# A change to a kernel

A Trainium2 kernel in raw Bass. Each change is traced through the code before it is run; then its result is given, and at the end why.

## The inputs

From the reference program:

~~~python
kernel_name = 'mk_gnn_preln_d4_gnn_r32_1e4fd7'
~~~

The reference program's inputs, by name, type and shape:

~~~text
x: float32 [3125, 256]
src: int32 [50000]
dst: int32 [50000]
edge_attr_64: float32 [50000, 64]
edge_weight: float32 [50000]
L1_gnn_Wq: float32 [256, 256]
L1_gnn_bq: float32 [256]
L1_gnn_Wk: float32 [256, 256]
L1_gnn_bk: float32 [256]
L1_gnn_Wv: float32 [256, 256]
L1_gnn_bv: float32 [256]
L1_gnn_We: float32 [256, 64]
L1_gnn_Wskip: float32 [256, 256]
L1_gnn_bskip: float32 [256]
L2_gnn_W0: float32 [256, 256]
L2_gnn_att_src0: float32 [1, 8, 32]
L2_gnn_att_dst0: float32 [1, 8, 32]
L2_gnn_b0: float32 [256]
L2_gnn_W1: float32 [64, 256]
L2_gnn_att_src1: float32 [1, 1, 64]
L2_gnn_att_dst1: float32 [1, 1, 64]
L2_gnn_b1: float32 [64]
L3_gnn_W: float32 [256, 256]
L3_gnn_W_e: float32 [64, 256]
L3_gnn_att_src: float32 [8, 32]
L3_gnn_att_dst: float32 [8, 32]
L3_gnn_att_edge: float32 [8, 32]
L3_gnn_bias: float32 [256]
L3_gnn_gamma: float32 [256]
L3_gnn_beta: float32 [256]
~~~

## The kernel

This version passes the check below. Parts that the changes do not touch are left out, as marked.

~~~python
from contextlib import ExitStack, contextmanager
import math
import numpy as np
import concourse.bass as bass
from concourse import mybir
F32 = mybir.dt.float32
I32 = mybir.dt.int32
ALU = mybir.AluOpType
ACT = mybir.ActivationFunctionType
AX = mybir.AxisListType
P = 125
N = 3125
NT = N // P
E = 50000
ET = E // P
D = 256
ED = 64
H = 8
C = D // H
ROT = 256
SLOT = 128
# ... lines 22 to 25 left out
SKIP = float(1 << 20)
UB = 2
LEVELS = 7
TWO_PI_HI = 6.28125
TWO_PI_LO = 2 * math.pi - TWO_PI_HI
PI = 3.1415925
class Tally:
    def __init__(self, eng, sem, base=0):
        self.eng, self.sem, self.base, self.n = eng, sem, base, 0
    def up(self, ins):
        ins.then_inc(self.sem, 1)
        self.n += 1
    def then(self, ins):
        self.up(ins)
        self.eng.wait_ge(self.sem, self.base + self.n)
@contextmanager
def phase(nc):
    with ExitStack() as ph:
        taken = []
        def take(name):
            taken.append(nc.alloc_semaphore(name))
            return taken[-1]
        ph.sem = take
        yield ph
        nc.clear_and_free_semaphores(taken)
        nc.all_engine_barrier()
def peeled(eng, count, body):
    body(0)
    with eng.Fori(1, count) as i:
        body(i)
def pool_wait(pool, sem, value):
    pool.wait_ge(sem, value)
    pool.nop(nofuse=True)
def constants_phase(nc, con):
    with phase(nc) as ph:
        ii = ph.enter_context(nc.sbuf_tensor("c_iota_i", [128, 256], I32))
        pi = ph.enter_context(nc.sbuf_tensor("c_part_i", [128, 1], I32))
        made = ph.sem("c_made")
        dv = ph.sem("c_dve")
        with nc.Block() as block:
            @block.gpsimd
            def _(pool):
                pool.iota(ii[:], [[1, 256]], base=0, channel_multiplier=0).then_inc(made, 1)
                pool.iota(pi[:], [[1, 1]], base=0, channel_multiplier=1).then_inc(made, 1)
            @block.vector
            def _(dve):
                c = Tally(dve, dv)
                c.up(dve.memset(con["ones"][:], 1.0))
                dve.wait_ge(made, 2)
                c.up(dve.tensor_copy(con["iota"][:], ii[:]))
                c.then(dve.tensor_copy(con["part"][:, 0:1], pi[:]))
                c.up(dve.tensor_scalar(con["part"][:, 1:2], con["part"][:, 0:1], 128.0, None, ALU.add))
                c.up(dve.tensor_scalar(con["iota1"][:], con["iota"][:, 0:128], 1.0, None, ALU.add))
                c.up(dve.tensor_scalar(con["ident"][:], con["iota"][:, 0:128], con["part"][:, 0:1], None, ALU.is_equal))
                c.then(dve.tensor_scalar(con["after"][:], con["iota"][:, 0:128], con["part"][:, 0:1], None, ALU.is_gt))
def rotation_list_phase(nc, con, w_e, src_e, dst_e, rlist):
    with phase(nc) as ph:
        sb = lambda n, s, d=F32: ph.enter_context(nc.sbuf_tensor(n, s, d))
        sem = lambda n: ph.sem(n)
        ident, after, ones = con["ident"], con["after"], con["ones"]
        srcf, dstf, w = sb("l0_src", [P, ET]), sb("l0_dst", [P, ET]), sb("l0_w", [P, ET])
        srci, dsti = sb("l0_srci", [P, ET], I32), sb("l0_dsti", [P, ET], I32)
        ti = sb("l0_ti", [P, ET], I32)
        ta, tb, tc, act_, ev, ver, rolei = (sb(f"l0_{n}", [P, ET]) for n in ("ta", "tb", "tc", "active", "event", "ver", "rolei"))
        pos = sb("l0_pos", [P, ET], I32)
# ... lines 91 to 94 left out
        istage = sb("l0_istage", [P, 2, 4], I32)
        psq = ph.enter_context(nc.psum_tensor("l0_psq", [128, 512], F32))
        psc = ph.enter_context(nc.psum_tensor("l0_psc", [128, 512], F32))
        (loaded, padset, filled, dv, angles, waves, versions, offsets, counted, placed, payset, staged) = (
            sem(f"l0_{n}") for n in ("loaded", "padset", "filled", "dve", "angles", "waves", "versions", "offsets",
                                     "counted", "placed", "payset", "staged"))
        scattered = [sem(f"l0_scattered{g}") for g in range(2)]
        with nc.Block() as block:
            @block.sync
            def _(sp):
                sp.dma_start(srci[:], src_e).then_inc(loaded, 16)
                sp.dma_start(dsti[:], dst_e).then_inc(loaded, 16)
                sp.dma_start(w[:], w_e).then_inc(loaded, 16)
                sp.wait_ge(padset, 2)
                sp.dma_start(rlist.rearrange("(p n) f -> p (n f)", p=128),
                             pad[:].rearrange("p n f -> p (n f)")).then_inc(filled, 16)
            @block.scalar
            def _(act):
                act.wait_ge(angles, 2)
                act.activation(pay[:, :, SIN], tb[:], ACT.Sin).then_inc(waves, 1)
                act.activation(pay[:, :, COS], tc[:], ACT.Sin).then_inc(waves, 1)
            @block.tensor
            def _(pe):
                pe.wait_ge(versions, 1)
                pe.matmul(psc[0:1, 0:ET], ones[0:P, 0:1], ver[:], start=True, stop=True).then_inc(counted, 1)
                pe.matmul(psq[0:P, 0:ET], after[0:P, 0:P], ver[:], start=True, stop=False)
                pe.wait_ge(offsets, 1)
                pe.matmul(psq[0:P, 0:ET], ones[0:1, 0:P], off[:], start=False, stop=True).then_inc(counted, 1)
# ... lines 123 to 185 left out
            def _(pool):
# ... lines 187 to 192 left out
                def body(i):
                    for g in range(2):
                        if not isinstance(i, int):
                            pool_wait(pool, scattered[g], i * 64)
                        at = (i * 2 + g) * 4
                        pool.tensor_copy(pstage[:, g], pay[:, bass.ds(at, 4), :]).then_inc(staged, 1)
                        pool.tensor_copy(istage[:, g], pos[:, bass.ds(at, 4)]).then_inc(staged, 1)
                        pool_wait(pool, staged, i * 4 + g * 2 + 2)
# ... lines 201 to 208 left out
def rotation_phase(nc, con, rlist, MT):
    with phase(nc) as ph:
        sb = lambda n, s, d=F32: ph.enter_context(nc.sbuf_tensor(n, s, d))
        sem = lambda n: ph.sem(n)
        ident, after, ones, iota, iota1, part = (con[k] for k in ("ident", "after", "ones", "iota", "iota1", "part"))
# ... lines 214 to 221 left out
        last = sb("r_last", [128, UB, 256])
        owt = sb("r_owt", [128, UB, 2, 128])
        ft, ub = sb("r_ft", [128, UB, 2, 128]), sb("r_ub", [128, UB, 256])
        M = sb("r_M", [128, 2, 256])
        ps_w = [ph.enter_context(nc.psum_tensor(f"r_psw{u}", [128, 512], F32)) for u in U]
        ps_n = [ph.enter_context(nc.psum_tensor(f"r_psn{u}", [128, 512], F32)) for u in U]
        ps_a = [ph.enter_context(nc.psum_tensor(f"r_psa{u}", [128, 512], F32)) for u in U]
        ps_m = [ph.enter_context(nc.psum_tensor(f"r_psm{u}", [128, 512], F32)) for u in U]
        dv = sem("r_dve")
        loaded, writes, rows, lset, built, uset, level, evac, fset, fsub, vset, vcp, mset, applied = (
            [sem(f"r_{n}{u}") for u in U] for n in ("loaded", "writes", "rows", "lset", "built", "uset", "level", "evac",
                                                    "fset", "fsub", "vset", "vcp", "mset", "applied"))
        minit, tset = sem("r_minit"), sem("r_tset")
        def count(eng):
            return eng.value_load(con["iterations"][0:1, 0:1], min_val=2, max_val=LIST_BLOCKS // UB)
        with nc.Block() as block:
            @block.sync
            def _(sp):
                def body(i):
                    for u in U:
                        if not isinstance(i, int):
                            sp.wait_ge(built[u], i)
                        row = (i * UB + u) * SLOT
                        sp.dma_start(cur[:, u, :], rlist[bass.ds(row + 1, SLOT), :]).then_inc(loaded[u], 16)
                        sp.dma_start(prev[:, u, :], rlist[bass.ds(row, SLOT), :]).then_inc(loaded[u], 16)
                peeled(sp, count(sp), body)
# ... lines 248 to 301 left out
                def body(i):
                    c = Tally(dve, dv, start + i * per[0])
                    for u in U:
                        build(c, i, u)
                    for u in U:
                        apply(c, i, u)
                    assert per[0] in (0, c.n) or i == 0
                    per[0] = c.n
# ... lines 310 to 329 left out
            def _(pool):
                def body(i):
                    for u in U:
                        if not isinstance(i, int):
                            pool_wait(pool, fset[u], i)
                        pool.tensor_copy(neu[:, u, 128:256], ident[:]).then_inc(lset[u], 1)
                peeled(pool, count(pool), body)
            @block.tensor
            def _(pe):
                def body(i):
# ... lines 340 to 346 left out
                    for k in range(LEVELS):
                        for u in U:
# ... lines 349 to 352 left out
                            mm = pe.matmul(z, ident[:], n[:, 128:256], start=False, stop=True)
                            if k < LEVELS - 1:
                                pe.matmul(ps_n[u][:, 0:128], n[:, 256:384], n[:, 0:128], start=True, stop=True)
                                mm = pe.matmul(ps_n[u][:, 256:384], n[:, 0:128], n[:, 256:384], start=True, stop=True)
                            mm.then_inc(level[u], 1)
                    for u in U:
                        pe.wait_ge(evac[u], (i + 1) * (LEVELS + 1))
                        for h in range(2):
                            mm = pe.matmul(ps_a[u][:, h * 128:h * 128 + 128], gat[:, u, 0, h * 128:h * 128 + 128], neu[:, u, 128:256],
                                           start=True, stop=True)
                        mm.then_inc(fset[u], 1)
                    for u in U:
# ... lines 365 to 371 left out
                        for h in range(2):
                            mm = pe.matmul(ps_a[u][:, 256:512], ft[:, u, h, :], M[:, h, :], start=(h == 0), stop=(h == 1))
                        mm.then_inc(vset[u], 1)
                        pe.wait_ge(vcp[u], i + 1)
                        for h in range(2):
                            mm = pe.matmul(ps_m[u][:, h * 256:h * 256 + 256], last[:, u, h * 128:h * 128 + 128], ub[:, u, :],
# ... lines 378 to 382 left out
                for a in range(2):
                    for b in range(2):
                        mm = pe.transpose(ps_w[0][:, a * 256 + b * 128:a * 256 + b * 128 + 128], M[:, b, a * 128:a * 128 + 128], ident[:])
                mm.then_inc(tset, 1)
USED = ET + NT - 1
CH = 16
STEPS = -(-USED // (2 * CH)) * CH * 2 - (CH if -(-USED // CH) % 2 else 0)
SQ = STEPS // 4
CT = STEPS // CH
CE = CT * P
BIG = 2.0 ** 90
AW = 272
G = 4
EPS = 1e-5
def graph_phase(nc, con, g, src2, dst2, dst_e, live):
    with phase(nc) as ph:
        sb = lambda n, s, d=F32: ph.enter_context(nc.sbuf_tensor(n, s, d))
        sem = lambda n: ph.sem(n)
        ident, ones, part = con["ident"], con["ones"], con["part"]
        B = NT - 1
# ... lines 403 to 413 left out
        ps_t = ph.enter_context(nc.psum_tensor("g_pst", [128, 512], F32))
        ps_c = ph.enter_context(nc.psum_tensor("g_psc", [128, 512], F32))
        ps_x = [ph.enter_context(nc.psum_tensor(f"g_psx{a}", [128, 512], F32)) for a in range(2)]
        ps_f = ph.enter_context(nc.psum_tensor("g_psf", [128, 512], F32))
        dv, iot, loaded, dset, compared, counted, kset, gathered, fset, turned, flagged, flagrow, evac = (
# ... lines 419 to 421 left out
        with nc.Block() as block:
            @block.sync
            def _(sp):
                sp.dma_start(lasti[:], dst_e[P - 1:P, :].to_broadcast([B, ET])).then_inc(loaded, 16)
                sp.wait_ge(lived, 1)
                body = live[1:1 + STEPS * P].rearrange("(j p e) -> p j e", j=4, e=P)
                sp.dma_start(body, lv[:]).then_inc(written, 16)
                ends = bass.AP(live.tensor, live.offset, [[STEPS * P + 2, 1], [STEPS * P + 1, 2], [1, 1]])
                sp.dma_start(ends, minus[:].rearrange("a (b c) -> a b c", c=1), allow_slow_non_contiguous=True).then_inc(written, 16)
                sp.wait_ge(written, 32)
                windows = bass.AP(live.tensor, live.offset, [[CE, CH], [1, CE + 2]])
                for h in range(H):
                    sp.dma_start(dn[h:128 - H + h + 1:H, :], windows).then_inc(dset, 16)
            @block.gpsimd
            def _(pool):
                pool.iota(stepi[:], [[1, STEPS]], base=0, channel_multiplier=0).then_inc(iot, 1)
                pool.wait_ge(kset, 1)
                for j in range(4):
                    for a, table in enumerate((src2, dst2)):
                        pool.indirect_dma_start(out=got[:, a, j, :], out_offset=None, in_=table,
                                                in_offset=bass.IndirectOffsetOnAxis(ap=kidx[:, j:j + 1], axis=0)).then_inc(gathered, 16)
            @block.tensor
            def _(pe):
                pe.wait_ge(compared, 1)
                pe.matmul(ps_t[0:1, 0:STEPS], ones[0:B, 0:1], comp[:], start=True, stop=True)
                for j in range(4):
                    mm = pe.matmul(ps_c[0:SQ, j:j + 1], comp[:, j * SQ:(j + 1) * SQ], ones[0:B, 0:1], start=True, stop=True)
                mm.then_inc(counted, 1)
                pe.wait_ge(fset, 1)
                for a in range(2):
                    for j in range(4):
                        mm = pe.transpose(ps_x[a][0:P, j * SQ:(j + 1) * SQ], gf[:, a, j, :], ident[0:SQ, 0:SQ])
# ... lines 454 to 459 left out
            def _(dve):
# ... lines 461 to 512 left out
                c.up(dve.tensor_copy(g["srcs"][:], ps_x[0][0:P, 0:STEPS]))
                c.up(dve.tensor_copy(g["dstl"][:], ps_x[1][0:P, 0:STEPS]))
                dve.wait_ge(flagrow, 1)
                row = g["chunk"]
# ... lines 517 to 523 left out
def dense_phase(nc, con, layer, X, acc, ntab, weight, width, bias, tables):
    U = 5
    with phase(nc) as ph:
        sb = lambda n, s, d=F32: ph.enter_context(nc.sbuf_tensor(f"d{layer}_{n}", s, d))
        sem = lambda n: ph.sem(f"d{layer}_{n}")
# ... lines 529 to 534 left out
        ps_t = [ph.enter_context(nc.psum_tensor(f"d{layer}_pst{b}", [128, 512], F32)) for b in range(2)]
        ps_o = [ph.enter_context(nc.psum_tensor(f"d{layer}_pso{b}", [128, 512 * banks], F32)) for b in range(3)]
        dv, spread, rooted, ready, hset, tset, tcopied, mmdone, evac = (
# ... lines 538 to 540 left out
        with nc.Block() as block:
# ... lines 542 to 586 left out
            def _(act):
# ... lines 588 to 590 left out
                def body(i):
                    for u in range(U):
                        n = i * U + u
                        if not isinstance(i, int):
                            act.wait_ge(evac, n - U + 1)
                        act.activation(hn[:, u, :], X[:, bass.ds(n, 1), :].rearrange("p a d -> p (a d)"), ACT.Relu,
                                       bias=nb[:, bass.ds(n, 1)], scale=rstd[:, bass.ds(n, 1)]).then_inc(hset, 1)
                    for u in range(U):
                        n = i * U + u
                        act.wait_ge(tset, n + 1)
                        act.copy(ht[:, u], ps_t[u % 2][:, 0:2 * P].rearrange("p (a m) -> p a m", a=2)).then_inc(tcopied, 1)
                peeled(act, NT // U, body)
            @block.tensor
            def _(pe):
                def turn(i, u):
# ... lines 606 to 609 left out
                    for a in range(2):
                        mm = pe.transpose(ps_t[u % 2][:, a * P:(a + 1) * P], hn[:, u, a * 128:(a + 1) * 128], ident[0:P, 0:P])
                    mm.then_inc(tset, 1)
                def multiply(i, u):
# ... lines 614 to 617 left out
                    for lo in range(0, width, 512):
                        hi = min(width, lo + 512)
                        for a in range(2):
                            mm = pe.matmul(ps_o[u % 3][0:P, lo:hi], ht[:, u, a, :], weight[:, a, lo:hi], start=(a == 0), stop=(a == 1))
                    mm.then_inc(mmdone, 1)
                def body(i):
                    for u in range(U):
                        turn(i, u)
                        if u:
                            multiply(i, u - 1)
                    multiply(i, U - 1)
# ... lines 629 to 631 left out
                def _(sp):
                    def body(i):
                        for u in range(U):
                            n = i * U + u
                            sp.wait_ge(evac, n + 1)
                            for table, lo, hi in tables:
                                sp.dma_start(table[bass.ds(n * P, P), :], stage[:, u, lo:hi]).then_inc(stored[u], 16)
                    peeled(sp, NT // U, body)
                    for u in range(U):
                        sp.wait_ge(stored[u], 16 * stores * (NT // U))
def node_tiles(nc, eng, word_row, at):
    word = eng.value_load(word_row[0:1, bass.ds(at, 1)], min_val=0, max_val=64 ** 4 - 1)
    return [(word >> (6 * u)) & 63 for u in range(G)]
def node_tile_of(nc, t):
    return nc.s_assert_within(t, 0, NT - 1, skip_runtime_bounds_check_because="a count of NT - 1 borders")
def load_attributes(nc, sp, g, b, at, attr, attr_t, done):
    back = node_tiles(nc, sp, g["aword"], at)
    for u in range(G):
        k = nc.s_assert_within(at * G + u - back[u], 0, ET - 1,
                               skip_runtime_bounds_check_because="the staircase stays inside the edge tiles")
        sp.dma_start(attr[:, b, u, :], attr_t[:, bass.ds(k * P, P)]).then_inc(done, 16)
def one_hot(dve, con, g, out, at):
    where = g["dstl"][:, bass.ds(at, G)]
    return dve.tensor_tensor(out, con["iota"][0:P, 0:P].unsqueeze(1).to_broadcast([P, G, P]),
                             where.unsqueeze(2).to_broadcast([P, G, P]), ALU.is_equal)
def score_phase(nc, con, g, layer, alpha, selfs, by_src, ntab, attr_t, we):
    first = layer == 1
    width = D if first else H
    nwidth = {1: D, 2: 2 * H, 3: H}[layer]
    edges = layer != 2
    ROUNDS = STEPS // (2 * G)
    with phase(nc) as ph:
        sb = lambda n, s, d=F32: ph.enter_context(nc.sbuf_tensor(f"s{layer}_{n}", s, d))
        sem = lambda n: ph.sem(f"s{layer}_{n}")
        psum = lambda n, w: ph.enter_context(nc.psum_tensor(f"s{layer}_{n}", [128, w], F32))
        istage = sb("istage", [P, 2, G], I32)
        rows = sb("rows", [P, 2, G, width])
        attr = sb("attr", [ED, 2, G, P])
        hot, cold = sb("hot", [P, 2, G, P]), sb("cold", [P, 2, G, P])
        ps_h = [psum(f"psh{b}", 512) for b in range(2)]
        ps_q = [psum("psq", 1024)] * 2 if first else [psum(f"psq{b}", 512) for b in range(2)]
        ps_e = [psum(f"pse{b}", 1024) for b in range(2)] if first else None
        staged = sem("staged")
        gathered, used, attrset, hset, hturned, hcopied, eset, qset, dv = (
            [sem(f"{n}{b}") for b in range(2)] for n in ("gathered", "used", "attrset", "hset", "hturned", "hcopied", "eset", "qset", "dve"))
        with nc.Block() as block:
            @block.gpsimd
            def _(pool):
                def body(i):
                    for b in range(2):
                        if not isinstance(i, int):
                            pool_wait(pool, used[b], i)
                        pool.tensor_copy(istage[:, b], g["srcs"][:, bass.ds((i * 2 + b) * G, G)]).then_inc(staged, 1)
                        pool_wait(pool, staged, i * 2 + b + 1)
                        for u in range(G):
                            pool.indirect_dma_start(out=rows[:, b, u, :], out_offset=None, in_=by_src,
                                                    in_offset=bass.IndirectOffsetOnAxis(ap=istage[:, b, u:u + 1], axis=0)
                                                    ).then_inc(gathered[b], 16)
                peeled(pool, ROUNDS, body)
            if edges:
                @block.sync
                def _(sp):
                    def body(i):
                        for b in range(2):
                            if not isinstance(i, int):
                                sp.wait_ge(qset[b], i)
                                sp.nop(nofuse=True)
                            load_attributes(nc, sp, g, b, i * 2 + b, attr, attr_t, attrset[b])
                    peeled(sp, ROUNDS, body)
            @block.scalar
            def _(act):
                def body(i):
                    for b in range(2):
                        act.wait_ge(hturned[b], i + 1)
                        act.copy(cold[:, b].rearrange("p u e -> p (u e)"), ps_h[b][0:P, 0:G * P]).then_inc(hcopied[b], 1)
                peeled(act, ROUNDS, body)
            @block.tensor
            def _(pe):
                def turn(i, b):
                    pe.wait_ge(hset[b], i + 1)
                    for u in range(G):
                        mm = pe.transpose(ps_h[b][0:P, u * P:(u + 1) * P], hot[:, b, u, :], con["ident"][0:P, 0:P])
                    mm.then_inc(hturned[b], 1)
                def spread(i, b):
                    ts = node_tiles(nc, pe, g["tword"], i * 2 + b)
                    if edges:
                        pe.wait_ge(attrset[b], 64 * i + 64)
                    if not isinstance(i, int):
                        pe.wait_ge(used[b], i)
                    if first:
                        for u in range(G):
                            mm = pe.matmul(ps_e[b][0:P, u * D:(u + 1) * D], attr[:, b, u, :], we, start=True, stop=True)
                        mm.then_inc(eset[b], 1)
                        if b:
                            pe.wait_ge(used[0], i + 1)
                        elif not isinstance(i, int):
                            pe.wait_ge(used[1], i)
                    pe.wait_ge(hcopied[b], i + 1)
                    for u in range(G):
# ... lines 731 to 734 left out
                        mm = pe.matmul(o, cold[:, b, u, :], ntab[:, bass.ds(t, 1), 0:nwidth].rearrange("p a d -> p (a d)"),
                                       start=layer != 3, stop=True)
                    mm.then_inc(qset[b], 1)
                def body(i):
                    for b in range(2):
                        turn(i, b)
                        spread(i, b)
                peeled(pe, ROUNDS, body)
            @block.vector
            def _(dve):
                def point(i, b):
                    one_hot(dve, con, g, hot[:, b], (i * 2 + b) * G).then_inc(hset[b], 1)
                def score(i, b):
                    s = rows[:, b]
                    at = (i * 2 + b) * G
                    out = alpha[:, bass.ds(at, G), :]
                    q = ps_q[b][0:P, 0:G * nwidth].rearrange("p (u d) -> p u d", u=G)
                    dve.wait_ge(gathered[b], 64 * i + 64)
                    if first:
                        dve.wait_ge(eset[b], i + 1)
                        dve.tensor_tensor(s, s, ps_e[b][0:P, :].rearrange("p (u d) -> p u d", u=G), ALU.add).then_inc(dv[b], 1)
# ... lines 756 to 759 left out
                        dve.tensor_reduce(out, s.rearrange("p u (h c) -> p u h c", h=H), AX.X, ALU.add).then_inc(used[b], 1)
                    else:
                        dve.wait_ge(qset[b], i + 1)
                        if layer == 2:
                            dve.tensor_copy(selfs[:, bass.ds(at, G), :], q[:, :, H:]).then_inc(dv[b], 1)
                        dve.tensor_tensor(out, s, q[:, :, 0:H], ALU.add).then_inc(used[b], 1)
                def body(i, last=False):
                    for b in range(2):
                        if b == 0 or not last:
                            n, nb = (i, 1) if b == 0 else (i + 1, 0)
                            if not (isinstance(n, int) and n == 0):
                                dve.wait_ge(hturned[nb], n)
                            point(n, nb)
                        score(i, b)
# ... lines 774 to 778 left out
def softmax_phase(nc, con, g, layer, alpha, selfs):
    with_self = layer == 2
    with phase(nc) as ph:
        sb = lambda n, s, d=F32: ph.enter_context(nc.sbuf_tensor(f"m{layer}_{n}", s, d))
        sem = lambda n: ph.sem(f"m{layer}_{n}")
        ident = con["ident"]
        at = sb("at", [128, CE])
        run_w, back_w = (sb(n, [128, STEPS * H]) for n in ("run", "back"))
        run, back = run_w[:, 0:CE], back_w[:, 0:CE]
        own = sb("own", [128, CE]) if with_self else None
        row, carry, shift, init = sb("row", [1, 128]), sb("carry", [1, 128]), sb("shift", [1, 128]), sb("init", [128, 1])
        ps = [ph.enter_context(nc.psum_tensor(f"m{layer}_ps{b}", [128, 512], F32)) for b in range(4)]
        ps_r = ph.enter_context(nc.psum_tensor(f"m{layer}_psr", [128, 512], F32))
        ps_c = ph.enter_context(nc.psum_tensor(f"m{layer}_psc", [128, 512], F32))
        dv, turned, copied, ended, rowed, shifted, colled, shiftd, powered, weighed, back_t, back_c = (
            sem(n) for n in ("dve", "turned", "copied", "ended", "rowed", "shifted", "colled", "shiftd", "powered", "weighed",
                             "back_t", "back_c"))
        arrays = [(alpha, at, back_w)] + ([(selfs, own, run_w)] if with_self else [])
        by_step = lambda x: x[0:P, :].rearrange("p (s m) -> p s m", s=CT)
        groups = [(a, s0, min(4, CT - s0)) for a in range(len(arrays)) for s0 in range(0, CT, 4)]
        scale = 1.0 / math.sqrt(C) if layer == 1 else 1.0
        chains = 4
        regrouped = sem("regrouped")
        with nc.Block() as block:
            @block.tensor
            def _(pe):
                pe.wait_ge(regrouped, len(arrays))
                for n, (a, s0, k) in enumerate(groups):
                    if n >= 4:
                        pe.wait_ge(copied, n - 3)
                    for j in range(k):
                        mm = pe.transpose(ps[n % 4][:, j * P:(j + 1) * P], by_step(arrays[a][2])[:, s0 + j], ident[0:P, 0:P])
                    mm.then_inc(turned, 1)
# ... lines 812 to 818 left out
                for n, (a, s0, k) in enumerate(groups):
                    if n >= 4:
                        pe.wait_ge(back_c, n - 3)
                    for j in range(k):
                        mm = pe.transpose(ps[n % 4][0:P, j * 128:(j + 1) * 128], arrays[a][1][:, (s0 + j) * P:(s0 + j + 1) * P], ident[:])
                    mm.then_inc(back_t, 1)
            @block.scalar
            def _(act):
                for n, (a, s0, k) in enumerate(groups):
                    act.wait_ge(turned, n + 1)
                    act.mul(arrays[a][1][:, s0 * P:(s0 + k) * P], ps[n % 4][:, 0:k * P], scale).then_inc(copied, 1)
                act.wait_ge(shiftd, 1)
                act.activation(at[:], at[:], ACT.Exp).then_inc(powered, 1)
                if with_self:
                    act.activation(own[:], own[:], ACT.Exp).then_inc(powered, 1)
                for n, (a, s0, k) in enumerate(groups):
                    act.wait_ge(back_t, n + 1)
                    view = arrays[a][0][:].rearrange("p (c s) h -> p s c h", c=CH)
                    act.copy(view[:, s0:s0 + k], ps[n % 4][0:P, 0:k * 128].rearrange("p (s c h) -> p s c h", s=k, h=H)).then_inc(back_c, 1)
            @block.vector
            def _(dve):
# ... lines 840 to 844 left out
                if layer != 1:
# ... lines 846 to 848 left out
                peak = at
                if with_self:
                    c.then(dve.tensor_tensor(back[:], at[:], own[:], ALU.max))
                    peak = back
                def scan(n, out, flags, src, start, op0, op1, flip):
# ... lines 854 to 856 left out
                    c.then(dve.tensor_copy(row[:].rearrange("a (h c) -> a h c", h=H), ps_r[0:1, 0:128].rearrange("a (c h) -> a h c", h=H)))
                    fl = g["chunk"][:, 1 if flip else (2 if op0 == ALU.mult else 0)]
                    r, y = (row[:, ::-1], carry[:, ::-1]) if flip else (row[:, :], carry[:, :])
# ... lines 860 to 863 left out
                    if flip:
                        dve.tensor_copy(s3[:, 0:CH - 1], y3[:, 1:CH]).then_inc(shifted, 1)
                    else:
                        dve.tensor_copy(s3[:, 1:CH], y3[:, 0:CH - 1]).then_inc(shifted, 1)
                    dve.wait_ge(colled, n + 1)
                    c.then(dve.tensor_copy(init[:], ps_c[:, 0:1]))
                    c.then(dve.tensor_tensor_scan(o, f, s, init[:], op0, op1))
                scan(0, run, g["startf"], peak, -BIG, ALU.add, ALU.max, False)
                scan(1, back, g["endf"], run, -BIG, ALU.add, ALU.max, True)
                if with_self:
                    c.up(dve.tensor_tensor(own[:], own[:], back[:], ALU.subtract))
                c.up(dve.tensor_tensor(at[:], at[:], back[:], ALU.subtract))
                dve.wait_ge(dv, c.n)
                dve.sem_inc(shiftd, 1)
                dve.wait_ge(powered, 2 if with_self else 1)
                scan(2, run, g["keep"], at, 0.0, ALU.mult, ALU.add, False)
                scan(3, back, g["endf"], run, -BIG, ALU.add, ALU.max, True)
                if with_self:
                    c.then(dve.tensor_tensor(back[:], back[:], own[:], ALU.add))
                c.then(dve.tensor_scalar(back[:], back[:], 1e-16, None, ALU.add))
                c.then(dve.reciprocal(back[:], back[:]))
                c.up(dve.tensor_tensor(at[:], at[:], back[:], ALU.mult))
                if with_self:
                    c.then(dve.tensor_tensor(own[:], own[:], back[:], ALU.mult))
                    c.up(dve.scalar_tensor_tensor(own[:], g["endf"][:], -1.0 / BIG, own[:], ALU.mult, ALU.mult))
                dve.wait_ge(dv, c.n)
                dve.sem_inc(weighed, 1)
# ... lines 891 to 921 stand in the diff
            if first:
# ... lines 923 to 1004 stand in the diff
        sb = lambda n, s, d=F32: ph.enter_context(nc.sbuf_tensor(f"e_{n}", s, d))
        sem = lambda n: ph.sem(f"e_{n}")
        h2, neg = sb("h2", [P, U, D]), sb("neg", [P, U, D])
        ws = sb("ws", [P, NT, H])
        alone = sb("alone", [P, NT])
        dv, loaded, low, powered, done = (sem(n) for n in ("dve", "loaded", "low", "powered", "done"))
        lo = [sem(f"loaded{u}") for u in range(U)]
        with nc.Block() as block:
            @block.sync
            def _(sp):
                def body(i):
                    for u in range(U):
                        n = i * U + u
                        if not isinstance(i, int):
                            sp.wait_ge(done, n - U + 1)
                        sp.dma_start(h2[:, u, :], table[bass.ds(n * P, P), :]).then_inc(lo[u], 16)
                peeled(sp, NT // U, body)
            @block.scalar
            def _(act):
                def body(i):
                    for u in range(U):
                        act.wait_ge(low, i * U + u + 1)
                        act.activation(neg[:, u, :], neg[:, u, :], ACT.Exp).then_inc(powered, 1)
                peeled(act, NT // U, body)
            @block.vector
            def _(dve):
                c = Tally(dve, dv)
                c.then(dve.tensor_scalar(alone[:], acc[:, :, D + H], 0.5, None, ALU.is_lt))
                c.then(dve.tensor_tensor(ws[:], acc[:, :, D:D + H], alone[:].unsqueeze(2).to_broadcast([P, NT, H]), ALU.add))
                start = c.n
                PER = 3 * U
                def body(i):
                    c = Tally(dve, dv, i * PER + start)
                    for u in range(U):
                        n = i * U + u
                        z = acc[:, bass.ds(n, 1), 0:D].rearrange("p a d -> p (a d)")
                        m = h2[:, u, :]
                        dve.wait_ge(lo[u], 16 * i + 16)
                        c.then(dve.tensor_tensor(m.rearrange("p (h c) -> p h c", h=H), m.rearrange("p (h c) -> p h c", h=H),
                                                 ws[:, bass.ds(n, 1), :].rearrange("p a h -> p (a h)").unsqueeze(2).to_broadcast([P, H, C]), ALU.mult))
                        c.then(dve.tensor_tensor(m, m, bias[:], ALU.add))
                        c.then(dve.tensor_tensor(z, z, m, ALU.add))
                        if not isinstance(i, int):
                            dve.wait_ge(done, n - U + 1)
                        dve.tensor_scalar(neg[:, u, :], z, 0.0, None, ALU.min).then_inc(low, 1)
                    for u in range(U):
                        n = i * U + u
                        z = acc[:, bass.ds(n, 1), 0:D].rearrange("p a d -> p (a d)")
                        x = X[:, bass.ds(n, 1), :].rearrange("p a d -> p (a d)")
# ... lines 1054 to 1057 left out
                low2 = [ph.sem(f"e_sum{u}") for u in range(U)]
                peeled(dve, NT // U, body)
def final_phase(nc, con, X, acc, gamma, beta, out):
    U = 5
    with phase(nc) as ph:
        sb = lambda n, s, d=F32: ph.enter_context(nc.sbuf_tensor(f"f_{n}", s, d))
        sem = lambda n: ph.sem(f"f_{n}")
# ... lines 1065 to 1067 left out
        dv, spread, rooted, ready, normed, done = (sem(n) for n in ("dve", "spread", "rooted", "ready", "normed", "done"))
        stored = [sem(f"stored{u}") for u in range(U)]
        with nc.Block() as block:
            @block.vector
            def _(dve):
                with dve.Fori(0, NT) as n:
                    dve.bn_stats(st[:, bass.ds(n, 1), :].rearrange("p a s -> p (a s)"),
                                 acc[:, bass.ds(n, 1), 0:D].rearrange("p a d -> p (a d)")).then_inc(dv, 1)
# ... lines 1076 to 1089 left out
                def body(i):
                    c = Tally(dve, dv, i * 2 * U + start)
                    for u in range(U):
                        n = i * U + u
                        dve.wait_ge(normed, n + 1)
                        c.then(dve.tensor_tensor(y[:, u, :], y[:, u, :], gamma[:], ALU.mult))
                        c.then(dve.tensor_tensor(y[:, u, :], y[:, u, :], beta[:], ALU.add))
                        dve.tensor_tensor(y[:, u, :], y[:, u, :], X[:, bass.ds(n, 1), :].rearrange("p a d -> p (a d)"), ALU.add).then_inc(done, 1)
                peeled(dve, NT // U, body)
            @block.scalar
            def _(act):
# ... lines 1101 to 1103 left out
                def body(i):
                    for u in range(U):
                        n = i * U + u
                        if not isinstance(i, int):
                            act.wait_ge(stored[u], 16 * i)
                        act.activation(y[:, u, :], acc[:, bass.ds(n, 1), 0:D].rearrange("p a d -> p (a d)"), ACT.Identity,
                                       bias=nb[:, bass.ds(n, 1)], scale=rstd[:, bass.ds(n, 1)]).then_inc(normed, 1)
                peeled(act, NT // U, body)
            @block.sync
            def _(sp):
                def body(i):
                    for u in range(U):
                        n = i * U + u
                        sp.wait_ge(done, n + 1)
                        sp.dma_start(out[bass.ds(n * P, P), :], y[:, u, :]).then_inc(stored[u], 16)
                peeled(sp, NT // U, body)
                for u in range(U):
                    sp.wait_ge(stored[u], 16 * (NT // U))
def weights_phase(nc, con, a, w):
    with phase(nc) as ph:
        sb = lambda n, s, d=F32: ph.enter_context(nc.sbuf_tensor(f"w_{n}", s, d))
# ... lines 1125 to 1127 left out
        loaded, folded = ph.sem("w_loaded"), ph.sem("w_folded")
        with nc.Block() as block:
            @block.sync
            def _(sp):
                rows = lambda x: x.rearrange("(a p) n -> p a n", p=128)
                loads = [(w["l1"][:], rows(a["w1"])), (w["l2"][:, :, 0:D], rows(a["w2"])), (w["l3"][:, :, 0:D], rows(a["w3"])),
                         (w["we1"][:], a["we1"]), (wedge[:], a["we3"]), (w["x"][:], a["x"].rearrange("(n p) d -> p n d", p=P))]
                for k in ("b1", "b2", "b3", "gamma", "beta"):
                    loads.append((w[k][:], a[k].to_broadcast([P, a[k].shape[1]])))
                for k in att:
                    loads.append((att[k][:], a[k].to_broadcast([128, D])))
                for dst, src in loads:
                    sp.dma_start(dst, src).then_inc(loaded, 16)
                con["loads"] = len(loads)
# ... lines 1142 to 1155 left out
def zero_phase(nc, acc, name):
    with phase(nc) as ph:
        z = ph.sem(name)
        with nc.Block() as block:
            @block.vector
            def _(dve):
                dve.memset(acc[:], 0.0).then_inc(z, 1)
def program(nc, a, out):
    with ExitStack() as ctx:
        sb = lambda n, s, d=F32: ctx.enter_context(nc.sbuf_tensor(n, s, d))
        dram = lambda n, r, c: nc.dram_tensor(n, (r, c), F32, kind="Internal").ap()
        con = {k: sb("con_" + k, [128, n]) for k, n in
               (("ident", 128), ("iota", 256), ("iota1", 128), ("after", 128), ("ones", 128), ("part", 2))}
# ... lines 1169 to 1182 left out
        g = {"srcs": sb("g_srcs", [P, STEPS], I32), "dstl": sb("g_dstl", [P, STEPS]),
             "tword": sb("g_tword", [1, STEPS // 4], I32), "aword": sb("g_aword", [1, STEPS // 4], I32),
             "startf": sb("g_start", [128, CE]), "endf": sb("g_end", [128, CE]), "keep": sb("g_keep", [128, CE]),
             "chunk": sb("g_chunk", [1, 3, 128])}
# ... lines 1187 to 1209 left out
def kernel(**inp):
# ... lines 1211 to 1214 left out
    row = lambda x: x.reshape(1, -1)
# ... lines 1216 to 1237 left out
~~~

## The check

Each version is built for the chip and then run in the instruction-level simulator with its race detector on. The run must end, and the outputs must be finite and agree with the reference within bounds. A version can fail by a data race, a semaphore race, a deadlock, NaN or inf, wrong values, a read of memory that it has not written, or a refusal by the build. The simulator fills memory that was never written with NaN and refuses most reads of bytes that still belong to an earlier tile.

## Change 1, to the kernel above

~~~diff
--- before.py
+++ after.py
@@ -891,31 +891,32 @@
 def message_phase(nc, con, g, layer, acc, weights, selfs, table, attr_t, we):
     first, with_self = layer == 1, layer == 2
     mw = D + H + 1 if with_self else D
+    pitch = 512 if with_self else D
+    B = 4
+    ROUNDS = STEPS // (B * G)
     with phase(nc) as ph:
         sb = lambda n, s, d=F32: ph.enter_context(nc.sbuf_tensor(f"a{layer}_{n}", s, d))
         sem = lambda n: ph.sem(f"a{layer}_{n}")
-        istage = sb("istage", [P, 2, G], I32)
-        rows = sb("rows", [P, 2, G, D])
-        msg = sb("msg", [P, 2, G, mw])
-        hot = sb("hot", [P, 2, G, P])
-        attr = sb("attr", [ED, 2, G, P])
-        ps_o = [ph.enter_context(nc.psum_tensor(f"a{layer}_pso{u}", [128, 512], F32)) for u in range(G)]
-        ps_e = [ph.enter_context(nc.psum_tensor(f"a{layer}_pse{b}", [128, 1024], F32)) for b in range(2)]
-        staged, edone, setup = sem("staged"), sem("edone"), sem("setup")
-        gathered, used, oset, aset, eset, hset, mset, summed, added = (
-            [sem(f"{n}{b}") for b in range(2)] for n in ("gathered", "used", "oset", "aset", "eset", "hset", "mset", "summed", "added"))
-        ROUNDS = STEPS // (2 * G)
+        istage = sb("istage", [P, B, G], I32)
+        msg = sb("msg", [P, B, G, mw])
+        away, hot = sb("away", [P, 2, G, P]), sb("hot", [P, B, G, P])
+        attr = sb("attr", [ED, B, G, P]) if first else None
+        ps_o = [ph.enter_context(nc.psum_tensor(f"a{layer}_pso{s}", [128, G * pitch], F32)) for s in range(2)]
+        ps_e = [ph.enter_context(nc.psum_tensor(f"a{layer}_pse{s}", [128, G * D], F32)) for s in range(2)] if first else None
+        staged, edone, setup, added, distant = sem("staged"), sem("edone"), sem("setup"), sem("added"), sem("distant")
+        gathered, oset, aset, eset, hset, mset, summed = (
+            [sem(f"{n}{b}") for b in range(B)] for n in ("gathered", "oset", "aset", "eset", "hset", "mset", "summed"))
         with nc.Block() as block:
             @block.gpsimd
             def _(pool):
                 def body(i):
-                    for b in range(2):
+                    for b in range(B):
                         if not isinstance(i, int):
-                            pool_wait(pool, used[b], i)
-                        pool.tensor_copy(istage[:, b], g["srcs"][:, bass.ds((i * 2 + b) * G, G)]).then_inc(staged, 1)
-                        pool_wait(pool, staged, i * 2 + b + 1)
+                            pool_wait(pool, summed[b], i)
+                        pool.tensor_copy(istage[:, b], g["srcs"][:, bass.ds((i * B + b) * G, G)]).then_inc(staged, 1)
+                        pool_wait(pool, staged, i * B + b + 1)
                         for u in range(G):
-                            pool.indirect_dma_start(out=rows[:, b, u, :], out_offset=None, in_=table,
+                            pool.indirect_dma_start(out=msg[:, b, u, 0:D], out_offset=None, in_=table,
                                                     in_offset=bass.IndirectOffsetOnAxis(ap=istage[:, b, u:u + 1], axis=0)
                                                     ).then_inc(gathered[b], 16)
                 peeled(pool, ROUNDS, body)
@@ -923,82 +924,99 @@
                 @block.sync
                 def _(sp):
                     def body(i):
-                        for b in range(2):
+                        for b in range(B):
                             if not isinstance(i, int):
                                 sp.wait_ge(eset[b], i)
                                 sp.nop(nofuse=True)
-                            load_attributes(nc, sp, g, b, i * 2 + b, attr, attr_t, aset[b])
+                            load_attributes(nc, sp, g, b, i * B + b, attr, attr_t, aset[b])
                     peeled(sp, ROUNDS, body)
-            if with_self:
-                @block.scalar
-                def _(act):
-                    act.wait_ge(setup, 1)
-                    def body(i):
-                        for b in range(2):
-                            if not isinstance(i, int):
-                                act.wait_ge(summed[b], i)
-                            act.copy(msg[:, b, :, D:D + H], selfs[:, bass.ds((i * 2 + b) * G, G), :]).then_inc(oset[b], 1)
-                    peeled(act, ROUNDS, body)
+            @block.scalar
+            def _(act):
+                def body(i):
+                    for b in range(B):
+                        n = i * B + b
+                        if not isinstance(i, int):
+                            act.wait_ge(summed[b], i)
+                        if with_self:
+                            act.copy(msg[:, b, :, D:D + H], selfs[:, bass.ds(n * G, G), :]).then_inc(oset[b], 1)
+                        if b >= 2:
+                            act.wait_ge(hset[b - 2], i + 1)
+                        elif not isinstance(i, int):
+                            act.wait_ge(hset[b + 2], i)
+                        for u in range(G):
+                            act.activation(away[:, b % 2, u, :], con["iota"][0:P, 0:P], ACT.Abs, scale=-1.0,
+                                           bias=g["dstl"][:, bass.ds(n * G + u, 1)]).then_inc(distant, 1)
+                        act.wait_ge(distant, (n + 1) * G)
+                        act.activation(hot[:, b], away[:, b % 2], ACT.Relu, scale=-1.0, bias=con["ones"][0:P, 0:1]).then_inc(hset[b], 1)
+                peeled(act, ROUNDS, body)
             @block.vector
             def _(dve):
                 def message(i, b):
-                    at = (i * 2 + b) * G
-                    if not isinstance(i, int):
-                        dve.wait_ge(summed[b], i)
-                    one_hot(dve, con, g, hot[:, b], at).then_inc(hset[b], 1)
-                    dve.wait_ge(gathered[b], 64 * i + 64)
-                    v = rows[:, b]
+                    n = i * B + b
+                    v = msg[:, b, :, 0:D]
+                    dve.wait_ge(gathered[b], 16 * G * i + 16 * G)
                     if first:
                         dve.wait_ge(eset[b], i + 1)
-                        dve.tensor_tensor(v, v, ps_e[b][0:P, :].rearrange("p (u d) -> p u d", u=G), ALU.add).then_inc(edone, 1)
-                        dve.wait_ge(edone, 2 * i + b + 1)
-                    dve.tensor_tensor(msg[:, b, :, 0:D].rearrange("p u (h c) -> p u h c", h=H), v.rearrange("p u (h c) -> p u h c", h=H),
-                                      weights[:, bass.ds(at, G), :].unsqueeze(3).to_broadcast([P, G, H, C]), ALU.mult).then_inc(used[b], 1)
+                        dve.tensor_tensor(v, v, ps_e[b % 2][0:P, :].rearrange("p (u d) -> p u d", u=G), ALU.add).then_inc(edone, 1)
+                        dve.wait_ge(edone, n + 1)
+                    v = v.rearrange("p u (h c) -> p u h c", h=H)
+                    dve.tensor_tensor(v, v, weights[:, bass.ds(n * G, G), :].unsqueeze(3).to_broadcast([P, G, H, C]), ALU.mult).then_inc(mset[b], 1)
                 def add(i, b, n):
-                    ts = node_tiles(nc, dve, g["tword"], i * 2 + b)
-                    dve.wait_ge(summed[b], n)
+                    ts = node_tiles(nc, dve, g["tword"], n)
+                    dve.wait_ge(summed[b], i + 1)
                     for u in range(G):
                         row = acc[:, bass.ds(node_tile_of(nc, ts[u]), 1), 0:mw].rearrange("p a d -> p (a d)")
-                        dve.tensor_tensor(row, row, ps_o[u][0:P, 0:mw], ALU.add).then_inc(added[b], 1)
-                        dve.wait_ge(added[b], 4 * n - 3 + u)
-                def body(i):
-                    message(i, 0)
-                    if not isinstance(i, int):
-                        add(i - 1, 1, i)
-                    message(i, 1)
-                    add(i, 0, i + 1)
+                        dve.tensor_tensor(row, row, ps_o[b % 2][0:P, u * pitch:u * pitch + mw], ALU.add).then_inc(added, 1)
+                        dve.wait_ge(added, n * G + u + 1)
+                def body(i):
+                    for b in range(B):
+                        message(i, b)
+                        if b >= 2:
+                            add(i, b - 2, i * B + b - 2)
+                        elif not isinstance(i, int):
+                            add(i - 1, b + 2, i * B + b - 2)
                 if with_self:
-                    for u in range(2):
-                        ins = dve.memset(msg[:, u, :, D + H:], 1.0)
-                    ins.then_inc(setup, 1)
-                    dve.wait_ge(setup, 1)
+                    dve.memset(msg[:, :, :, D + H:], 1.0).then_inc(setup, 1)
                 peeled(dve, ROUNDS, body)
-                add(ROUNDS - 1, 1, ROUNDS)
+                for b in (B - 2, B - 1):
+                    add(ROUNDS - 1, b, (ROUNDS - 1) * B + b)
             @block.tensor
             def _(pe):
                 def edges(i, b):
-                    pe.wait_ge(aset[b], 64 * i + 64)
-                    if not isinstance(i, int):
-                        pe.wait_ge(used[b], i)
+                    n = i * B + b
+                    pe.wait_ge(aset[b], 16 * G * i + 16 * G)
+                    if b >= 2 or not isinstance(i, int):
+                        pe.wait_ge(edone, n - 1)
                     for u in range(G):
-                        mm = pe.matmul(ps_e[b][0:P, u * D:(u + 1) * D], attr[:, b, u, :], we, start=True, stop=True)
+                        mm = pe.matmul(ps_e[b % 2][0:P, u * D:(u + 1) * D], attr[:, b, u, :], we, start=True, stop=True)
                     mm.then_inc(eset[b], 1)
-                def body(i):
-                    for b in range(2):
-                        if first:
-                            edges(i, b)
-                        pe.wait_ge(hset[b], i + 1)
-                        pe.wait_ge(used[b], i + 1)
-                        if with_self:
-                            pe.wait_ge(oset[b], i + 1)
-                        if b:
-                            pe.wait_ge(added[0], 4 * i + 4)
-                        elif not isinstance(i, int):
-                            pe.wait_ge(added[1], 4 * i)
-                        for u in range(G):
-                            mm = pe.matmul(ps_o[u][0:P, 0:mw], hot[:, b, u, :], msg[:, b, u, :], start=True, stop=True)
-                        mm.then_inc(summed[b], 1)
-                peeled(pe, ROUNDS, body)
+                def total(i, b):
+                    n = i * B + b
+                    pe.wait_ge(hset[b], i + 1)
+                    pe.wait_ge(mset[b], i + 1)
+                    if with_self:
+                        pe.wait_ge(oset[b], i + 1)
+                    if b >= 2 or not isinstance(i, int):
+                        pe.wait_ge(added, (n - 1) * G)
+                    for u in range(G):
+                        mm = pe.matmul(ps_o[b % 2][0:P, u * pitch:u * pitch + mw], hot[:, b, u, :], msg[:, b, u, :], start=True, stop=True)
+                    mm.then_inc(summed[b], 1)
+                def body(i, last=False):
+                    for b in range(B):
+                        total(i, b)
+                        if first and b < 2:
+                            edges(i, b + 2)
+                        elif first and not last:
+                            edges(i + 1, b - 2)
+                if first:
+                    edges(0, 0)
+                    edges(0, 1)
+                if with_self:
+                    pe.wait_ge(setup, 1)
+                body(0)
+                with pe.Fori(1, ROUNDS - 1) as i:
+                    body(i)
+                body(ROUNDS - 1, last=True)
 def attention_end_phase(nc, con, X, acc, table, bias):
     U = 5
     with phase(nc) as ph:
~~~

### Trace

1. Hunks in order.
 - Header of `message_phase`: `B = 4`, `pitch`, `ROUNDS = STEPS // (B * G)`. `rows` goes; `msg`, `hot`, `attr` and `istage` get four slots; `away` is new. `ps_o` and `ps_e` become two wide PSUM tensors each. `used` goes; `added` is single, `distant` is new.
 - Pool: gathers straight into `msg[:, b, u, 0:D]`, guarded by `summed[b]`.
 - Sync: attribute loads over four slots.
 - Scalar: now in every layer; builds `hot` by Abs, then Relu.
 - Vector: `message` in place, `add` two steps late on `added`.
 - Tensor: `edges` two steps ahead, `total`, with the last trip peeled as `body(ROUNDS - 1, last=True)`.

2. Shapes. ET = 400 and NT = 25, so USED = 424 and STEPS = 14·32 − 16 = 432. ROUNDS = 432 / 16 = 27 exactly, steps n = 0..107. Layer 1 PSUM: `ps_o` 2 × 1024 fp32 is 4 banks and `ps_e` 2 × 1024 is 4, so 8. Layer 2: 2 × 2048 fp32 is 8 banks, with no `ps_e`. Layer 3: 4 banks. At pitch 512 the 265 columns stay within one bank, and at pitch 256 each output stays within half a bank. That fits. In SBUF the layer 1 tiles come to 64 + 16384 + 12000 + 8000 bytes per partition, about 36 KB. `softmax_phase` holds `at`, `run` and `back` at about 41 KB, and about 55 KB with `own`, so growth here does not set the peak on the printed lines.

3. Pool and sync slots. Does a gather overwrite `msg` while a matmul reads it? Pool waits `summed[b] >= i` on trip i, and the i-th increment comes from the last matmul of `total(i-1, b)`. The Trainium skill says matmuls complete in program order, so that increment covers all four. `istage[:, b]` is covered by the chain gathered, `mset`, `summed`. `attr` waits `eset[b] >= i`. All three hold.

4. Scalar values. Is `hot` still one-hot? Abs(−iota + dstl) is 0 at a match and at least 1 elsewhere for integer `dstl`; Relu(1 − away) gives 1 or 0. The lines that finish `dstl` are partly left out; the printed line copies an integer gather through a transpose. Both operands of the bias are `[P, 1]` columns in SBUF, legal for the engine.

5. Scalar ordering. Relu waits `distant >= (n+1)*G`, the full count of Abs writes so far. Rewriting `away[:, b % 2]` at step n needs the Relu of step n − 2: for b = 2, 3 `hset[b-2] >= i+1`; for b = 0, 1 on later trips `hset[b+2] >= i`. Both name step n − 2. `hot[:, b]` waits `summed[b] >= i`. Closed.

6. Layer 2 columns of `msg`: gather 0..255, scalar copy 256..263, memset column 264. They are disjoint, and PE waits `setup`, `oset` and `mset`. The removed scalar wait on `setup` guarded only disjoint bytes.

7. Vector counts. `add` runs n = 0 and 1 in trip 0 (b = 2, 3). In trip i it runs n = 4i−2 to 4i+1, and at the end 106 and 107. Each wait `added >= n*G + u + 1` equals the running count; the final total is 432. The tile word index matches: `add(i - 1, b + 2, i * B + b - 2)` is step 4(i−1) + b + 2.

8. `edges` on PE. The guard is `if b >= 2 or not isinstance(i, int): pe.wait_ge(edone, n - 1)`. In `body(0)`, `edges(i + 1, b - 2)` passes i = 1, a Python int, with b = 0. Thus steps 4 and 5 skip the wait. Can `edges(1, 0)` overwrite `ps_e[0]` while the vector engine reads it for step 2? PE has just passed `total(0, 2)`, which waits `mset[2] >= 1`; that multiply was issued after `dve.wait_ge(edone, 3)`, so the read for step 2 was finished. Step 5 follows `total(0, 3)` in the same way. The skipped wait is redundant here.

9. `total` has the same form of guard: `if b >= 2 or not isinstance(i, int): pe.wait_ge(added, (n - 1) * G)`. Trip 0, n = 0 and 1: nothing was in `ps_o` before, so the skip is right. Middle trip i = 5, a loop register: n = 20 waits `added >= 76`, meaning `add` of step 18 is complete; right for `ps_o[0]`.
 Last trip: `body(ROUNDS - 1, last=True)` passes i = 26, a Python int. For b = 0, n = 104, and the guard is false, so no wait on `added` is emitted. The same holds for b = 1, n = 105.

10. Does another wait cover that? `total(26, 0)` writes `ps_o[0]`, whose earlier content is step 102, read by `add(25, 2, 102)`. It waits only `hset[0] >= 27` and `mset[0] >= 27` (and `oset` in layer 2).
 - `mset[0]` reaches 27 at the multiply of `message(26, 0)`. The vector order in that trip is `message(i, 0)`, then `add(i - 1, 2, 102)`. The increment thus comes before the read of step 102.
 - `hset[0]` depends on scalar work and on `summed[0] >= 26`, so not on that add.
 - Earlier PE waits: `total(25, 3)` waited `added >= 102*4 = 408`, which covers steps up to 101. Step 102 needs 412. In layer 1 the `edges(26, 1)` issued next waits `edone >= 104`, whose 104th increment is step 103, also before the add.
 Nothing orders the four matmuls into `ps_o[0]` after the four vector reads of it.

11. Timing of that pair: once `mset[0]` is 27, PE may start at once, while the vector engine goes on to the four reads of `ps_o[0]`, each with a wait on `added`. `hot` for step 104 needs only `summed[0] >= 26`, long met, so it is likely ready. The Trainium skill says a TensorE write and a VectorE access to one bank and quadrant are not arbitrated and raise a collision. Step 105 has the same hole: `mset[1] >= 27` comes after add 102 but before add 103, and `edges(26, 2)` between them asks of the vector engine only `edone >= 105`.

12. Remaining check, deadlock. `total(n)` needs message n and add n−2; message n needs the gather and `eset`, freed by step n−4 and by `edges` issued after `total(n-2)`. There is no cycle.

13. Weighing: space, values, slots and counts hold; the skipped `edone` wait is covered. The unordered write of `ps_o` against `add` of steps 102 and 103 is present in every layer, first met at the end of layer 1's message phase. Wrong sums could follow, but the unordered PSUM accesses are what the race detector should report first.

Verdict before the run: it fails with a data race (chance of passing: 4 in 100).

### Result

The version failed with a data race.

~~~text
PsumBankConflict: PSUM bank conflict (core 0): PE WRITE(a1_pso0) and the earlier DVE READ(a1_pso0) both use PSUM bank 0, partitions 0-31, and nothing orders them: the earlier instruction is DVE instruction #3021 and engine PE is only synchronized with DVE instructions through #3020.
Prior Instruction I-4198 : DVE TensorTensor out=[dt.float32@x_set:R[DVE_tmp_4205][[6400, 125], [1, 256]]] in=[dt.float32@x_set:R[DVE_tmp_4205][[6400, 125], [1, 256]], dt.float32@a1_pso0_set:[[1024, 125], [1, 256]]] op=AluOpType.add  update:S[a1_added]++1
Current Instruction I-4764 :  PE Matmult wait:S[a1_mset0]>=27 out=[dt.float32@a1_pso0_set:[[1024, 125], [1, 256]]] in=[dt.float32@a1_msg_set:[[4096, 125], [1, 256]], dt.float32@a1_hot_set:[[2000, 125], [1, 125]]] start_tensor_calc=True stop_tensor_calc=True tile_size=(128, 128) tile_position=(0, 0) 
~~~

## Trying a fix

Steps 9 and 10 found it: the matmul gated only by `a1_mset0` >= 27 is `total(26, 0)`, step 104. The DVE read of `a1_pso0`, #3021, lies one past #3020, the last DVE instruction that PE is synchronized with; it belongs to `add(25, 2, 102)`.

~~~diff
--- before.py
+++ after.py
@@ -986,5 +986,5 @@
                     n = i * B + b
                     pe.wait_ge(aset[b], 16 * G * i + 16 * G)
-                    if b >= 2 or not isinstance(i, int):
+                    if not isinstance(i, int) or n >= 2:
                         pe.wait_ge(edone, n - 1)
                     for u in range(G):
@@ -997,5 +997,5 @@
                     if with_self:
                         pe.wait_ge(oset[b], i + 1)
-                    if b >= 2 or not isinstance(i, int):
+                    if not isinstance(i, int) or n >= 2:
                         pe.wait_ge(added, (n - 1) * G)
                     for u in range(G):
~~~

Steps 104 and 105 now wait for `added` to reach 412 and 416, so both adds finish before their banks are rewritten. Those adds need only `summed` of steps 102 and 103, already issued, so no cycle arises. The same guard in `edges` gains waits of 3 and 4 on `edone`, already met. Steps 0 and 1 still skip. The remaining risk is a second fault hidden in layers 2 and 3 or in left-out lines. Chance of passing: 88 in 100.

The patched version passed the check.

The run confirms the wait on `added` as the cure; it proves nothing of the `edges` hunk alone, and the patched version was not run on a chip. The new `edges` waits repeat order held through `mset`; no part of the change is lost. "gated only by" omits `pe.wait_ge(hset[b], i + 1)`. "need only `summed`" omits vector order: `message(26, 0)` and `message(26, 1)` come first, with waits on `gathered` and, in layer 1, `eset`; neither needs `total` of step 104 or 105, so there is still no cycle.

## Why change 1 failed

The deciding rule, from the message: a PE write and a DVE read of one bank and quadrant need an ordering. Before the change `peeled` made `body(0)` the one call with a Python int, so the test "is a Python int" did mean "first trip", and `pe.wait_ge(added[1], 4 * i)` was emitted on every later trip.

A chip is exposed too: by the Trainium skill's PSUM page such accesses, if they overlap, raise `PSUM_COLLISION` and mostly corrupt the read; an earlier write would replace unread sums (not run).

The trace in hindsight. The forecast of a data race was right. Steps 9 and 10 decided it, and both hold: the guard drops the wait on the last trip, and the earlier waits stop one step short. Step 8 recounts correctly: `edges(1, 0)` is covered through `mset[2]`, which follows `edone >= 3`. The second hole in step 11, step 105 against add 103, has no run of its own; the patched version closes it with `added >= 416`. Step 1's "become" is wrong for `ps_e`: it was already two tensors of 1024 columns, and the change only drops it outside layer 1. Step 4 leaned on left-out lines for `dstl`, as it said, and step 2's space comparison on printed tiles alone.

To carry over. When a change peels another trip of a loop with a Python integer, recheck every `isinstance(i, int)` guard that stood for "first trip", and compare the waits emitted for the new trip with the last slot reuse.
